# A change to a kernel

A Trainium2 kernel in raw Bass. Each change is traced through the code before it is run; then its result is given, and at the end why.

## The inputs

From the reference program:

~~~python
kernel_name = 'mk_seq_postln_d2_jaxref_r8_1ad02a'
~~~

The reference program's inputs, by name, type and shape:

~~~text
L0_attn_x: float32 [4, 512, 256]
L0_attn_Wq: float32 [256, 256]
L0_attn_Wk: float32 [256, 256]
L0_attn_Wv: float32 [256, 256]
L0_attn_Wo: float32 [256, 256]
L0_attn_Wb: float32 [256, 16]
L0_ffn_amp_w: float32 [256, 256]
L0_ffn_amp_b: float32 [256]
L0_ffn_ph_w: float32 [256, 256]
L0_ffn_ph_b: float32 [256]
L0_ffn_ent_w: float32 [2, 256, 1024]
L0_ffn_ent_b: float32 [2, 1024]
L0_ffn_ent_pw: float32 [2, 1024, 256]
L0_ffn_ent_pb: float32 [2, 256]
L0_ffn_path_w: float32 [2, 2, 256, 256]
L0_ffn_path_b: float32 [2, 2, 256]
L0_ffn_phase: float32 [2, 2, 256]
L0_ffn_ln3_g: float32 [2, 256]
L0_ffn_ln3_b: float32 [2, 256]
L0_ffn_ln4_g: float32 [2, 256]
L0_ffn_ln4_b: float32 [2, 256]
L1_attn_c_attn_w: float32 [288, 256]
L1_attn_c_attn_b: float32 [288]
L1_attn_c_proj_w: float32 [256, 256]
L1_attn_c_proj_b: float32 [256]
L1_ffn_Wg: float32 [256, 8]
L1_ffn_W: float32 [8, 256, 256]
L1_ffn_b: float32 [8, 256]
~~~

## The kernel

This version passes the check below. Parts that the changes do not touch are left out, as marked.

~~~python
from contextlib import ExitStack
import numpy as np
import concourse.bass as bass
from concourse import mybir
ALU = mybir.AluOpType
ACT = mybir.ActivationFunctionType
AX = mybir.AxisListType
F32 = mybir.dt.float32
BF16 = mybir.dt.bfloat16
P = 128
B, N, D, H = 4, 512, 256, 16
HD = D // H
KD = D // P
R = 32
NT = N // R
G4 = 4
NG = NT // G4
HG = H // 4
CH = 16
EPS_L2, EPS_LN = 1e-6, 1e-5
SCALE = HD ** -0.5
SLOT = 32
NGRP = B * HG
E = 8
PI = float(np.pi)
class Ctx:
    pass
def semaphores(nc, ctx, prefix):
    held = []
    ctx.callback(lambda: (nc.clear_and_free_semaphores(held), nc.all_engine_barrier()))
    def sem(name):
        held.append(nc.alloc_semaphore(prefix + name))
        return held[-1]
    return sem
def bcast(ap, dims):
    return bass.AP(tensor=ap.tensor, offset=ap.offset, ap=[list(ap.ap[0])] + [list(d) for d in dims])
def rows_bcast(dram, offset, n):
    return bass.AP(tensor=dram.tensor, offset=dram.offset + offset, ap=[[0, P], [1, n]])
def phase_qkv(nc, g):
    with ExitStack() as ctx:
        sb = lambda n, s, d=F32: ctx.enter_context(nc.sbuf_tensor(n, s, d))
        sem = semaphores(nc, ctx, "")
        WC = 3 * D + H
        w = sb("l0_wqkvb", [P, KD, WC])
        xT = sb("l0_xT", [P, G4, KD, P])
        qk = g.QKR
        t1 = sb("rope_t1", [P, G4, 2 * D])
        t2 = sb("rope_t2", [P, G4, 2 * D])
        qp = sb("q_slot_rows", [P, G4, H, 32])
        QKT = [g.rows32k[:, 8 * 2 * D:].rearrange("p (x b i) -> p x b i", x=8, b=B), sb("q_kb_T", [P, 8, B, P])]
        cosT, sinT = sb("rope_cos", [P, NT, HD]), sb("rope_sin", [P, NT, HD])
        ss = sb("k_sumsq", [P, G4, H])
        ld_x, ld_w, ld_c = sem("x_loaded"), sem("w_loaded"), sem("consts_loaded")
        xT_ps, xT_sb = sem("xT_in_psum"), sem("xT_in_sbuf")
        qk_ps, v_ps, qk_sb, v_sb = sem("qk_in_psum"), sem("v_in_psum"), sem("qk_in_sbuf"), sem("v_in_sbuf")
        bexp, beta_ok = sem("beta_exp"), sem("beta_steps")
        pad_ok, cos_ok, sin_ok, rot_ok = sem("pads_filled"), sem("cos_product"), sem("sin_product"), sem("rotated")
        sq_ok, ss_ok, rs_ok, kn_ok, kb_ok, kr_ok = (sem("k_squared"), sem("k_sums"), sem("k_rsqrt"), sem("kn_rows"), sem("kb_slot_rows"), sem("k_rows"))
        heads_st = g.heads_st
        op_ps, kk_sb, qt_sb = sem("operandT_psum"), sem("kT_and_kbT_sbuf"), sem("qT_sbuf")
# ... lines 61 to 66 stand in the diff
                sp.dma_start(g.X[R * b:R * b + R, :, :], x_d[b].rearrange("(c i) d -> i c d", i=R)).then_inc(ld_x, 16)
            sp.dma_start(g.idf[:, :], g.ident_d).then_inc(ld_c, 16)
# ... lines 69 to 81 stand in the diff
                act.dma_start(w[:, :, j * D:(j + 1) * D], wd.rearrange("(k p) n -> p k n", p=P)).then_inc(ld_w, 16)
            act.dma_start(w[:, :, 3 * D:], g.Wb.rearrange("(k p) n -> p k n", p=P)).then_inc(ld_w, 16)
            def transposed(c):
                act.wait_ge(xT_ps, c + 1)
                if c >= G4:
                    act.wait_ge(v_ps, c - G4 + 1)
                nc.scalar.copy(xT[:, c % G4, :, :], ps[:, c % 2, 0:KD * P].rearrange("p (k m) -> p k m", k=KD)).then_inc(xT_sb, 1)
            def rows(c):
                act.wait_ge(qk_ps, c + 1)
                if c >= 8 and c % G4 == 0:
                    act.wait_ge(kn_ok, c // G4 - 1)
                nc.scalar.copy(qk[:, c % 8, :], ps[:, 2 + c % 2, :]).then_inc(qk_sb, 1)
            def operands(c):
                q, o = c // G4, c % G4 * R
                act.wait_ge(op_ps, 2 * c + 2)
                nc.scalar.copy(g.KT[:, :, c, :], ps[:, 6, :].rearrange("p (g m) -> p g m", g=HG)).then_inc(kk_sb, 1)
                if q >= 2 and c % G4 == 0:
                    act.wait_ge(heads_st[q % 2], 16 * 5 * (q // 2))
                nc.scalar.copy(QKT[q % 2][:, 4:8, :, o:o + R], ps[:, 6, :].rearrange("p (x b i) -> p x b i", x=4, b=B)).then_inc(kk_sb, 1)
            for q in range(NG + 1):
                for j in range(G4):
                    if q < NG:
                        transposed(q * G4 + j)
                        rows(q * G4 + j)
                if q < NG:
                    act.wait_ge(v_sb, (q + 1) * G4)
                    gs = slice(q * G4, (q + 1) * G4)
                    nc.scalar.activation(g.beta[:, gs, :], g.beta[:, gs, :], ACT.Exp, scale=-1.0).then_inc(bexp, 1)
                if q >= 1:
                    for j in range(G4):
                        operands((q - 1) * G4 + j)
                if q >= 1:
                    act.wait_ge(kn_ok, q)
                    nc.scalar.copy(g.VK[:, (q - 1) * G4:q * G4, :, HD:2 * HD], g.KBP[:, (q - 1) * G4:q * G4, :, 0:HD]).then_inc(kr_ok, 1)
                if q < NG:
# ... lines 117 to 122 stand in the diff
            nc.vector.memset(g.eps[:, 1:2], EPS_L2).then_inc(pad_ok, 1)
            nc.vector.memset(qp[:, :, :, :], 0.0).then_inc(pad_ok, 1)
            def evac(c):
                dve.wait_ge(v_ps, c + 1)
                nc.vector.tensor_copy(g.VK[:, c, :, 0:HD], ps[:, 4 + c % 2, 0:D].rearrange("p (h e) -> p h e", h=H))
                nc.vector.tensor_copy(g.beta[:, c, :], ps[:, 4 + c % 2, D:D + H]).then_inc(v_sb, 1)
            def group(q):
                gs = slice(q * G4, (q + 1) * G4)
                rs = slice(q % 2 * G4, q % 2 * G4 + G4)
                be = g.beta[:, gs, :]
                dve.wait_ge(bexp, q + 1)
                nc.vector.tensor_scalar(be, be, 0.5, 0.5, ALU.mult, ALU.add).then_inc(beta_ok, 1)
                dve.wait_ge(qk_sb, (q + 1) * G4)
                if q == 0:
                    dve.wait_ge(ld_c, 48)
                else:
                    dve.wait_ge(rot_ok, 2 * q)
                t1v = t1[:, :, :].rearrange("p c (h e) -> p c h e", e=HD)
                qv = qk[:, rs, :].rearrange("p c (h e) -> p c h e", e=HD)
                cv = bcast(cosT[:, gs, :], [[HD, G4], [0, 2 * H], [1, HD]])
                nc.vector.tensor_tensor(t1v, qv, cv, ALU.mult).then_inc(cos_ok, 1)
                dve.wait_ge(beta_ok, 2 * q + 1)
                nc.vector.reciprocal(be, be).then_inc(beta_ok, 1)
                dve.wait_ge(sq_ok, q + 1)
                if q:
                    dve.wait_ge(kn_ok, q)
                nc.vector.tensor_reduce(ss[:, :, :], t2[:, :, D:].rearrange("p c (h e) -> p c h e", e=HD), AX.X, ALU.add).then_inc(ss_ok, 1)
                dve.wait_ge(sin_ok, 4 * (q + 1))
                dve.wait_ge(cos_ok, q + 1)
                nc.vector.tensor_tensor(qk[:, rs, D:], t1[:, :, D:], t2[:, :, D:], ALU.add).then_inc(rot_ok, 1)
                dve.wait_ge(rs_ok, 2 * q + 1)
                nc.vector.reciprocal(ss[:, :, :], ss[:, :, :]).then_inc(rs_ok, 1)
                dve.wait_ge(pad_ok, 3)
                if q:
                    dve.wait_ge(op_ps, 2 * q * G4 - 1)
                nc.vector.tensor_tensor(qp[:, :, :, HD:2 * HD], t1v[:, :, 0:H, :], t2[:, :, 0:D].rearrange("p c (h e) -> p c h e", e=HD), ALU.add).then_inc(rot_ok, 1)
            def q_operands(c):
                q, o = c // G4, c % G4 * R
                dve.wait_ge(op_ps, 2 * c + 1)
                if q >= 2 and c % G4 == 0:
                    dve.wait_ge(heads_st[q % 2], 16 * 5 * (q // 2))
                nc.vector.tensor_copy(QKT[q % 2][:, 0:4, :, o:o + R], ps[:, 7, :].rearrange("p (x b i) -> p x b i", x=4, b=B)).then_inc(qt_sb, 1)
            for q in range(NG + 1):
                if q < NG:
                    for j in range(G4):
                        evac(q * G4 + j)
                if q >= 1:
                    for j in range(G4):
                        q_operands((q - 1) * G4 + j)
                if q < NG:
                    group(q)
        @block.gpsimd
        def _(pool):
            def group(q):
                gs = slice(q * G4, (q + 1) * G4)
                rs = slice(q % 2 * G4, q % 2 * G4 + G4)
                qv = qk[:, rs, :].rearrange("p c (h e) -> p c h e", e=HD)
                t2v = t2[:, :, :].rearrange("p c (h e) -> p c h e", e=HD)
                pool.wait_ge(qk_sb, (q + 1) * G4)
                if q:
                    pool.wait_ge(rot_ok, 2 * q)
                nc.gpsimd.tensor_tensor(t2[:, :, D:], qk[:, rs, D:], qk[:, rs, D:], ALU.mult).then_inc(sq_ok, 1)
                for h in (0, H):
                    if h:
                        pool.wait_ge(ss_ok, q + 1)
                    for lo, hi in ((0, 8), (8, 0)):
                        sv = bcast(sinT[:, gs, lo:lo + 8], [[HD, G4], [0, H], [1, 8]])
                        nc.gpsimd.tensor_tensor(t2v[:, :, h:h + H, lo:lo + 8], qv[:, :, h:h + H, hi:hi + 8], sv, ALU.mult).then_inc(sin_ok, 1)
                pool.wait_ge(rs_ok, 2 * q + 2)
                pool.wait_ge(rot_ok, 2 * q + 1)
                kv = qk[:, rs, D:].rearrange("p c (h e) -> p c h e", e=HD)
                nc.gpsimd.tensor_tensor(g.KBP[:, gs, :, 0:HD], kv, bcast(ss[:, :, :], [[H, G4], [1, H], [0, HD]]), ALU.mult).then_inc(kn_ok, 1)
                pool.wait_ge(kn_ok, q + 1)
                pool.wait_ge(beta_ok, 2 * q + 2)
                nc.gpsimd.tensor_tensor(g.KBP[:, gs, :, HD:2 * HD], g.KBP[:, gs, :, 0:HD], bcast(g.beta[:, gs, :], [[H, G4], [1, H], [0, HD]]), ALU.mult).then_inc(kb_ok, 1)
            pool.wait_ge(ld_c, 48)
            for q in range(NG):
                group(q)
        @block.tensor
        def _(pe):
# ... lines 203 to 210 left out
            def project(c):
# ... lines 212 to 220 left out
                for k in range(KD):
                    last = nc.tensor.matmul(ps[:, 4 + c % 2, 0:D + H], xT[:, c % G4, k, :], w[:, k, 2 * D:], start=(k == 0), stop=(k == KD - 1))
                last.then_inc(v_ps, 1)
            def operands(c):
                q, j = c // G4, c % G4
                def heads(n, src):
                    for x in range(HG):
                        last = nc.tensor.transpose(ps[:, 6 + n % 2, x * P:(x + 1) * P], src[:, 4 * x:4 * x + 4, :].rearrange("p h e -> p (h e)"), g.idf[:, :])
# ... lines 229 to 234 left out
                if c >= 1:
                    pe.wait_ge(kk_sb, 2 * c)
# ... lines 237 to 245 left out
            for j in range(G4):
                operands((NG - 1) * G4 + j)
def phase_delta(nc, g):
# ... lines 249 to 251 left out
    with ExitStack() as both:
        sb = lambda n, s, d=F32: both.enter_context(nc.sbuf_tensor(n, s, d))
        VA = sb("v_new", [P, NV, H, 2 * HD])
        IS = sb("eye_and_state", [P, 2, B, 2, 2, HD])
        eye, minus, half = sb("slot_eye", [P, 2 * HD]), sb("slot_minus_one", [P, 2]), sb("half_rows", [P, 2])
        delta_blocks(nc, g, ps, UW, VA, IS, eye, minus, half)
        delta_scan(nc, g, ps, UW, VA, IS, minus, half, NV, NB2)
def delta_blocks(nc, g, ps, UW, VA, IS, eye, minus, half):
    with ExitStack() as ctx:
        sb = lambda n, s, d=F32: ctx.enter_context(nc.sbuf_tensor(n, s, d))
        sem = semaphores(nc, ctx, "")
        AT = g.AT
        L = sb("block_A", [P, CH, H, CH])
        T = sb("block_inv", [P, CH, H, CH])
        tmp = sb("update", [P, 64 * CH])
        bl, bh = sb("block_beta", [P, CH, H]), sb("block_beta_by_slot", [P, CH, H])
        ND, NQ = 3, NT // 4
        TD = [t.rearrange("p (c x h i) -> p c x h i", c=2, x=2 * B, h=H) for t in (g.rows32k[:, 0:2 * P * H], g.rows32k[:, 2 * P * H:4 * P * H],
                                                                                  L[:, :, :, :].rearrange("p j h i -> p (j h i)"))]
        gram_ps, l_ok, bl_ok, bh_ok, la_ok, t_init, t_step = (sem("gram_psum"), sem("block_A_loaded"), sem("block_beta_loaded"), sem("block_beta_sorted"),
# ... lines 272 to 274 left out
        ld, start_ok = sem("chain_consts_loaded"), sem("chain_start")
        td_zero, td_ld, uw_ps = sem("inv_diagonals_zeroed"), [sem(f"inv_diagonal_loaded{i}") for i in range(ND)], sem("uw_psum")
        block = ctx.enter_context(nc.Block())
        def diagonal(copy, c, b):
            r = slice(R * b, R * b + R)
            src = ps[r, 4 * (c % 2):4 * (c % 2) + 4, :].rearrange("p j (q m) -> p j q m", q=HG)[:, :, :, R * b:R * b + R].rearrange("p j q (f m) -> p j q f m", f=2)
            return copy(AT[r, c, :, :, :, :].rearrange("p f j q m -> p j q f m"), src)
        def uw_rows(copy, c):
            return copy(UW[:, :, c, :], ps[:, c % 4, :].rearrange("p (q m) -> p q m", q=HG))
        def load_blocks(eng, q, hf):
            eng.wait_ge(gram_st[q], 16)
            for b in range(B):
                p0 = 2 * NT * b + 8 * q + hf
                src = bass.AP(tensor=g.gram_d.tensor, offset=((R * b + CH * hf) * NT + 4 * q) * 2 * CH * H + hf * CH * H,
                              ap=[[2 * CH * H, 4], [NT * 2 * CH * H, CH], [1, CH * H]])
                eng.dma_start(L[p0:p0 + 7:2, :, :, :].rearrange("p j h i -> p j (h i)"), src).then_inc(l_ok, 16)
        def load_inverse(eng, n, hf):
            if n < ND:
                eng.wait_ge(td_zero, 1 if n < 2 else 2)
            else:
                eng.wait_ge(uw_ps, 2 * (n - ND) + 2)
            eng.wait_ge(inv_st, 16)
            for b in range(B):
                r0, p0 = R * b + CH * hf, 2 * NT * b + 4 * n + hf
                src = bass.AP(tensor=g.inv_d.tensor, offset=p0 * CH * CH * H, ap=[[CH * H, CH], [2 * CH * CH * H, 2], [1, CH * H]])
                eng.dma_start(TD[n % ND][r0:r0 + CH, :, 2 * b + hf, :, :].rearrange("p c h i -> p c (h i)"), src).then_inc(td_ld[n % ND], 16)
        @block.tensor
        def _(pe):
            for c in range(NT):
# ... lines 304 to 306 left out
                for gq in range(HG):
                    for j in range(4):
                        kt = g.KT[SLOT * j:SLOT * j + HD, gq, c, :]
                        last = nc.tensor.matmul(ps[:, 4 * (c % 2) + j, gq * P:(gq + 1) * P], kt, kt, start=True, stop=True)
                last.then_inc(gram_ps, 1)
            for i in range(2):
                pe.wait_ge(at_ok[i], 2 * NT)
            for c in range(NT):
                n = c // 2
                if c % 2 == 0:
                    pe.wait_ge(td_ld[n % ND], 16 * 8 * (n // ND + 1))
                if c >= 4:
                    pe.wait_ge(uw_ok[c % 2], c // 2 - 1)
                for gq in range(HG):
                    for j in range(4):
                        last = nc.tensor.matmul(ps[SLOT * j:SLOT * j + SLOT, c % 4, gq * P:(gq + 1) * P], g.VK[:, c, 4 * gq + j, :],
                                                TD[n % ND][:, c % 2, :, HG * j + gq, :], start=True, stop=True)
                last.then_inc(uw_ps, 1)
        @block.vector
        def _(dve):
            dve.wait_ge(g.heads_st[0], 16 * 5 * NG // 2)
            for c in range(NT):
                dve.wait_ge(gram_ps, c + 1)
                for b in range(2):
                    diagonal(nc.vector.tensor_copy, c, b).then_inc(at_ok[0], 1)
            dve.wait_ge(l_ok, 16 * 2 * B * NQ)
            dve.wait_ge(bh_ok, 1)
            for j in range(0, CH, 4):
                lj = L[:, j:j + 4, :, j + 1:].rearrange("p j h i -> p (j h) i")
                nc.vector.tensor_tensor(lj, lj, bcast(bh[:, j:j + 4, :], [[1, 4 * H], [0, CH - 1 - j]]), ALU.mult).then_inc(la_ok, 1)
            dve.wait_ge(t_init, CH + 1)
            for j in range(CH - 1):
                n_m, n_i = j + 1, CH - 1 - j
                t = bcast(tmp[:, :], [[H * n_i, n_m], [n_i, H], [1, n_i]])
                a = bcast(L[:, j, :, j + 1:], [[0, n_m], [CH, H], [1, n_i]])
                tj = bcast(T[:, 0:1, :, j:j + 1], [[H * CH, n_m], [CH, H], [0, n_i]])
                ti = T[:, 0:n_m, :, j + 1:]
                if j == 0:
                    dve.wait_ge(la_ok, CH // 4)
                if j:
                    dve.wait_ge(t_step, 2 * j)
                nc.vector.tensor_tensor(t, a, tj, ALU.mult).then_inc(t_step, 1)
                dve.wait_ge(t_step, 2 * j + 1)
                nc.vector.tensor_tensor(ti, ti, t, ALU.subtract).then_inc(t_step, 1)
            for c in range(0, NT, 2):
                dve.wait_ge(uw_ps, c + 1)
                uw_rows(nc.vector.tensor_copy, c).then_inc(uw_ok[0], 1)
        @block.scalar
        def _(act):
            act.wait_ge(g.heads_st[0], 16 * 5 * NG // 2)
            for c in range(NT):
                act.wait_ge(gram_ps, c + 1)
                for b in range(2, B):
                    diagonal(nc.scalar.copy, c, b).then_inc(at_ok[1], 1)
                if c % 4 == 3 and c > 3:
                    load_blocks(act, c // 4 - 1, 1)
            load_blocks(act, NQ - 1, 1)
            for n in range(ND):
                load_inverse(act, n, 1)
            for c in range(1, NT, 2):
                act.wait_ge(uw_ps, c + 1)
                uw_rows(nc.scalar.copy, c).then_inc(uw_ok[1], 1)
                if c // 2 + ND < NT // 2:
                    load_inverse(act, c // 2 + ND, 1)
        @block.gpsimd
        def _(pool):
            for i in range(2):
                pool.wait_ge(g.heads_st[i], 16 * 5 * NG // 2)
            nc.gpsimd.memset(T[:, :, :, :], 0.0).then_inc(t_init, 1)
            pool.wait_ge(t_init, 1)
            for m in range(CH):
                nc.gpsimd.memset(T[:, m, :, m], 1.0).then_inc(t_init, 1)
            pool.wait_ge(bl_ok, 16 * 2 * B)
            nc.gpsimd.tensor_copy(bh[:, :, :].rearrange("p i (j q) -> p i j q", j=4), bl[:, :, :].rearrange("p i (q j) -> p i j q", j=4)).then_inc(bh_ok, 1)
            nc.gpsimd.memset(VA[:, :, :, :], 1.0).then_inc(start_ok, 1)
            pool.wait_ge(ld, 48)
            for f in range(2):
                for q in range(2):
                    nc.gpsimd.tensor_copy(IS[:, f, :, :, q, :], bcast(eye[:, :], [[0, B], [HD, 2], [1, HD]])).then_inc(start_ok, 1)
            pool.wait_ge(l_ok, 16 * 2 * B * NQ)
            nc.gpsimd.memset(g.rows32k[:, :], 0.0).then_inc(td_zero, 1)
            pool.wait_ge(t_step, 2 * (CH - 1))
            nc.gpsimd.memset(L[:, :, :, :], 0.0).then_inc(td_zero, 1)
        @block.sync
        def _(sp):
            sp.wait_ge(g.beta_st, 16)
            for b in range(B):
                for hf in range(2):
                    src = bass.AP(tensor=g.beta_d.tensor, offset=(R * b + CH * hf) * NT * H, ap=[[H, NT], [NT * H, CH], [1, H]])
                    p0 = 2 * NT * b + hf
                    sp.dma_start(bl[p0:p0 + 2 * NT - 1:2, :, :], src).then_inc(bl_ok, 16)
            sp.dma_start(eye[:, :], g.chain_d[:, 0:2 * HD]).then_inc(ld, 16)
            sp.dma_start(minus[:, :], g.chain_d[:, 2 * HD:2 * HD + 2]).then_inc(ld, 16)
            sp.dma_start(half[:, :], g.chain_d[:, 2 * HD + 2:2 * HD + 4]).then_inc(ld, 16)
            for q in range(NQ):
                for i in range(2):
                    sp.wait_ge(at_ok[i], 8 * (q + 1))
                sp.dma_start(g.gram_d[:, 4 * q:4 * q + 4, :], AT[:, 4 * q:4 * q + 4, :, :, :, :].rearrange("p c f j q m -> p c (f j q m)")).then_inc(gram_st[q], 16)
                if q:
                    load_blocks(sp, q - 1, 0)
            load_blocks(sp, NQ - 1, 0)
            sp.wait_ge(t_step, 2 * (CH - 1))
            sp.dma_start(g.inv_d[:, :], T[:, :, :, :].rearrange("p m h i -> p (m h i)")).then_inc(inv_st, 16)
            for n in range(NT // 2):
                load_inverse(sp, n, 0)
            sp.wait_ge(ld, 48)
def delta_scan(nc, g, ps, UW, VA, IS, minus, half, NV, NB2):
    with ExitStack() as ctx:
        sem = semaphores(nc, ctx, "")
        mask_ld, ones_ok = sem("mask_loaded"), sem("ones_rows")
        g.maskq = g.forever.enter_context(nc.sbuf_tensor("mask_q_rows", [P, N], F32, side="right"))
        g.QS, g.KS = (g.ring.enter_context(nc.sbuf_tensor(n, [P, g.NS, HG, N], F32, side="right")) for n in ("q_heads", "kb_heads"))
        is_ok, vn_ps, vn_ok, su_ps = ([sem(f"{n}{f}") for f in range(2)] for n in ("eye_and_state", "v_new_psum", "v_new_rows", "state_psum"))
        va_out = [sem(f"v_new_stored{i}") for i in range(NV)]
        block = ctx.enter_context(nc.Block())
        VO = 2 * 2 * HD
        @block.tensor
        def _(pe):
            for s in range(NB2):
                c = s // 2
                for f in range(2):
                    if s:
                        pe.wait_ge(is_ok[f], 2 * s)
                    for q in range(2):
                        for x in range(2):
                            for b in range(B):
                                last = nc.tensor.matmul(ps[R * b:R * b + R, 4 * f + x, VO + 2 * HD * q:VO + 2 * HD * (q + 1)],
                                                        UW[64 * x:64 * x + 64, 2 * f + q, c, R * b:R * b + R], IS[64 * x:64 * x + 64, f, b, :, q, :], start=True, stop=True)
                    last.then_inc(vn_ps[f], 1)
                if s + 1 < NB2:
                    for f in range(2):
                        pe.wait_ge(vn_ok[f], s + 1)
                        for q in range(2):
                            for x in range(2):
                                h0 = 4 * (2 * f + q) + 2 * x
                                for b in range(B):
                                    last = nc.tensor.matmul(ps[64 * x:64 * x + 64, 4 * f + b, 0:VO].rearrange("p (j q e) -> p j q e", j=2, q=2)[:, :, q, :],
                                                            g.KBP[R * b:R * b + R, c, h0:h0 + 2, :].rearrange("p h e -> p (h e)"), VA[R * b:R * b + R, s % NV, h0:h0 + 2, 0:HD],
                                                            start=True, stop=True)
                        last.then_inc(su_ps[f], 1)
        @block.vector
        def _(dve):
            for s in range(1, NB2):
                for f in range(2):
                    if s > 1:
                        dve.wait_ge(is_ok[f], 2 * s - 2)
                    dve.wait_ge(su_ps[f], s)
                    for j in range(2):
                        st = IS[:, f, :, j, :, :].rearrange("p b q e -> p b (q e)")
                        nc.vector.scalar_tensor_tensor(out=st, in0=ps[:, 4 * f:4 * f + 4, 2 * HD * j:2 * HD * (j + 1)], scalar=minus[:, j:j + 1], in1=st,
                                                       op0=ALU.mult, op1=ALU.add).then_inc(is_ok[f], 1)
        @block.scalar
        def _(act):
            for s in range(NB2):
                for f in range(2):
                    act.wait_ge(vn_ps[f], s + 1)
                    if s >= NV:
                        act.wait_ge(va_out[s % NV], 16 * B * (s // NV))
                    nc.scalar.activation(VA[:, s % NV, 8 * f:8 * f + 8, 0:HD].rearrange("p (q x j) e -> p q x j e", q=2, x=2),
                                         ps[:, 4 * f:4 * f + 2, VO:2 * VO].rearrange("p x (q j e) -> p q x j e", q=2, j=2), ACT.Copy,
                                         scale=half[:, s % 2:s % 2 + 1]).then_inc(vn_ok[f], 1)
        @block.gpsimd
        def _(pool):
            nc.gpsimd.memset(g.KS[:, :, :, :], 1.0).then_inc(ones_ok, 1)
            for i in range(2):
                pool.wait_ge(g.heads_st[i], 16 * 5 * NG // 2)
            pool.wait_ge(ones_ok, 1)
            for b in range(g.NS):
                pool.wait_ge(vn_ok[1], (25, NB2 - 1, NB2)[b])
                load_heads(pool, g, b)
        @block.sync
        def _(sp):
            sp.dma_start(g.maskq[:, :], g.maskq_d).then_inc(mask_ld, 16)
            for s in range(NB2):
                c, hf = s // 2, s % 2
                for f in range(2):
                    sp.wait_ge(vn_ok[f], s + 1)
                for b in range(B):
                    i0, r0 = R * (c % 4) + CH * hf, R * b + CH * hf
                    sp.dma_start(g.VN[i0:i0 + CH, b, c // 4, :], VA[r0:r0 + CH, s % NV, :, :].rearrange("p h e -> p (h e)")).then_inc(va_out[s % NV], 16)
            for i in range(NV):
                sp.wait_ge(va_out[i], 16 * B * len(range(i, NB2, NV)))
            sp.wait_ge(mask_ld, 16)
# ... lines 490 to 505 left out
def load_heads(eng, g, b):
    s = b % g.NS
    for x, dst, r0, n in [(0, g.QS, 0, P)] + [(1, g.KS, SLOT * j + HD, HD) for j in range(4)]:
        eng.dma_start(dst[r0:r0 + n, s, :, :], g.heads_d[x, r0:r0 + n].rearrange("p (x b n) -> p x b n", x=HG, b=B)[:, :, b, :]).then_inc(g.heads_ld[b], 16)
def phase_attention(nc, g, name, OT, QT, KT, streamed, max_row, va):
    with ExitStack() as ctx:
        sb = lambda n, s, d=F32: ctx.enter_context(nc.sbuf_tensor(f"{name}_{n}", s, d))
# ... lines 513 to 527 left out
        def _(sp):
            if streamed:
                for b in range(g.NS, B):
                    sp.wait_ge(e_ps, 2 * UNITS * HG * (b - g.NS + 1))
                    load_heads(sp, g, b)
        @block.tensor
        def _(pe):
            def scoresT(G, u, i, part):
                b, gq, j = G // HG, G % HG, 2 * (u % 2) + i
# ... lines 537 to 545 left out
                r = slice(SLOT * j, SLOT * j + SLOT)
# ... lines 547 to 549 left out
            def rows(G, u, i, part):
                b, gq, j = G // HG, G % HG, 2 * (u % 2) + i
# ... lines 552 to 558 left out
                r = slice(SLOT * j, SLOT * j + SLOT)
# ... lines 560 to 567 left out
            def pv(G, kb, o):
                b, gq = G // HG, G % HG
# ... lines 570 to 574 left out
                for j in range(4):
                    last = nc.tensor.matmul(ps[SLOT * j:SLOT * j + SLOT, PV_BANK, kb * P:N], va(b, kb, 4 * gq + j), PT[:, G % 2, j, o:o + w], start=(kb == 0), stop=(kb == 3))
# ... lines 577 to 596 left out
        def _(dve):
            nc.vector.memset(mx[:, :, :, :], 0.0).then_inc(zero_ok, 1)
            dve.wait_ge(zero_ok, 1)
            for n, (G, u) in enumerate(ROW_ORDER):
                b, gq = G // HG, G % HG
                dve.wait_ge(row_ps, n + 1)
                if u < UNITS:
                    h0 = 2 * (u % 2)
                    for t, o in ROWS[u]:
                        w = (t + 1) * P
                        for i in range(2):
                            out = mx[:, G % 2, t, SLOT * (h0 + i) + max_row:SLOT * (h0 + i) + max_row + 1]
# ... lines 609 to 616 left out
        def _(act):
            def out_group(G):
                b, gq = G // HG, G % HG
                act.wait_ge(pv_ok, G + 1)
                nc.scalar.copy(OT[:, gq, :, R * b:R * b + R], ps[:, PV_BANK, :].rearrange("p (c i) -> p c i", c=NT)).then_inc(ot_sb, 1)
# ... lines 622 to 642 left out
class LayerNorm:
    def __init__(self, nc, ctx, name, eps):
        self.nc = nc
        sb = lambda n, s: ctx.enter_context(nc.sbuf_tensor(f"{name}_{n}", s, F32))
# ... lines 647 to 680 left out
def phase_out_proj(nc, g, name, OT, load_w, bias):
    with ExitStack() as ctx:
        sb = lambda n, s, d=F32: ctx.enter_context(nc.sbuf_tensor(f"{name}_{n}", s, d))
        sem = semaphores(nc, ctx, f"{name}_")
        ps = g.ps
        rec = sb("inv_sum", [P, 2, H])
        on = sb("heads", [P, 2, D])
# ... lines 688 to 698 left out
        def _(pe):
            def rows(c):
                if c >= 2:
                    pe.wait_ge(on_ok, c - 1)
                for q in range(HG):
# ... lines 704 to 730 left out
        def _(dve):
            def heads(c):
# ... lines 733 to 735 left out
                v = ps[:, c % 2, :].rearrange("p (h e) -> p h e", h=H)
                nc.vector.reciprocal(rec[:, c % 2, :], v[:, :, HD]).then_inc(rec_ok, 1)
                dve.wait_ge(rec_ok, c + 1)
                nc.vector.tensor_tensor(on[:, c % 2, :].rearrange("p (h e) -> p h e", h=H), v[:, :, 0:HD],
                                        bcast(rec[:, c % 2, :], [[1, H], [0, HD]]), ALU.mult).then_inc(on_ok, 1)
# ... lines 741 to 775 left out
def alloc_ffn_weights(nc, g, ctx):
    F4 = 4 * D
    sb = lambda n, s: ctx.enter_context(nc.sbuf_tensor(f"wt_{n}", s, F32))
# ... lines 779 to 799 left out
def phase_weights(nc, g):
    F4 = 4 * D
    KF = F4 // P
    with ExitStack() as ctx:
        sb = lambda n, s, d=F32: ctx.enter_context(nc.sbuf_tensor(f"wt_{n}", s, d))
# ... lines 805 to 808 left out
        ld, ldp = g.ffn_ld, g.phase_ld
# ... lines 810 to 816 left out
        def _(dve):
            p0, p1 = ph[:, 0, :], ph[:, 1, :]
# ... lines 819 to 825 left out
            step(nc.vector.tensor_scalar(kk[:, :], p0, 1.0 / (2 * PI), None, ALU.mult))
# ... lines 827 to 831 left out
            for cc in (c1, c2, c3):
                step(nc.vector.scalar_tensor_tensor(out=p0, in0=kk[:, :], scalar=-cc, in1=p0, op0=ALU.mult, op1=ALU.add))
            step(nc.vector.tensor_scalar(p0, p0, 3.1415925, -3.1415925, ALU.min, ALU.max))
            step(nc.vector.scalar_tensor_tensor(out=p1, in0=p0, scalar=-1.0, in1=p0, op0=ALU.mult, op1=ALU.min))
            step(nc.vector.tensor_scalar(p1, p1, PI / 2, None, ALU.add))
            dve.wait_ge(sin_ok, 1)
            step(nc.vector.tensor_tensor(p0, p0, p1, ALU.add))
            dve.wait_ge(ld, 16 * NLD)
            for l in range(2):
                mod = [p0[:, (2 * l + q) * D:(2 * l + q + 1) * D] for q in range(2)]
# ... lines 842 to 844 left out
            step(nc.vector.tensor_tensor(pb[:, :], pb[:, :], p0, ALU.mult))
# ... lines 846 to 864 left out
        def _(pe):
            pe.wait_ge(ld, 16 * NLD)
# ... lines 867 to 887 left out
def phase_ffn(nc, g):
    with ExitStack() as ctx:
        sb = lambda n, s, d=F32: ctx.enter_context(nc.sbuf_tensor(f"ffn_{n}", s, d))
# ... lines 891 to 907 left out
        def _(pe):
            def xpose(n):
                if n >= 2:
                    pe.wait_ge(t_sb, n - 1)
                if n < NT:
                    src = g.X[:, n, :]
                elif n < 2 * NT:
                    pe.wait_ge(h0_ok, 2 * ((n - NT) // G4 + 1))
                    src = Hh[:, n - NT, :]
                else:
                    pe.wait_ge(h_ok, n - 2 * NT + 1)
                    src = Hh[:, n % NT, :]
                for k in range(KD):
                    last = nc.tensor.transpose(ps[:, n % 2, k * P:(k + 1) * P], src[:, k * P:(k + 1) * P], g.idf[:, :])
# ... lines 922 to 945 left out
        def _(act):
# ... lines 947 to 958 left out
            for q in range(NG):
# ... lines 960 to 964 left out
            for q in range(NG):
# ... lines 966 to 980 left out
        def _(dve):
# ... lines 982 to 985 left out
            for q in range(NG):
# ... lines 987 to 1024 left out
        def _(pool):
            for q in range(NG):
# ... lines 1027 to 1053 left out
def load_l1_qkv(sp, g):
# ... lines 1055 to 1063 left out
    for j in range(4):
        for x in range(HG + 1):
            o = HD * (4 * x + j) if x < HG else D
            sp.dma_start(g.qk_bias[SLOT * j:SLOT * j + HD, x:x + 1], bass.AP(tensor=cb.tensor, offset=o, ap=[[1, HD], [1, 1]])).then_inc(g.l1_ld, 16)
    sp.dma_start(g.v_bias[:, :], rows_bcast(cb, D + HD, HD)).then_inc(g.l1_ld, 16)
    sp.dma_start(g.cpb[:, :], rows_bcast(d["L1_attn_c_proj_b"], 0, D)).then_inc(g.l1_ld, 16)
L1_LOADS = 5 + 4 * (HG + 1) + 2
def phase_l1_qkv(nc, g):
    with ExitStack() as ctx:
        sb = lambda n, s, d=F32: ctx.enter_context(nc.sbuf_tensor(f"l1q_{n}", s, d))
# ... lines 1074 to 1076 left out
        wq, wv = sb("c_attn_slotsT", [P, KD, HG + 1, 4, SLOT]), sb("c_attn_vT", [P, KD, HD])
        xT = sb("xT", [P, KD, B, N])
        ld = g.l1_ld
# ... lines 1080 to 1082 left out
        NU = (HG + 1) * B
        @block.tensor
        def _(pe):
            pe.wait_ge(ld, 16 * L1_LOADS)
            for j in range(5):
# ... lines 1088 to 1090 left out
                for k in range(KD):
                    src = ca[0:n, j, k * P:(k + 1) * P] if j < 3 else cp[:, j - 3, k * P:(k + 1) * P]
                    last = nc.tensor.transpose(ps[:, j % 2, k * P:k * P + n], src, g.idf[0:n, 0:n])
# ... lines 1094 to 1102 left out
            for b in range(B):
# ... lines 1104 to 1108 left out
            for u in range(NU):
                b, x = u // (HG + 1), u % (HG + 1)
# ... lines 1111 to 1116 left out
        def _(act):
            act.wait_ge(pad_ok, 1)
            for j in range(5):
                act.wait_ge(w_ps, j + 1)
                src = ps[:, j % 2, 0:KD * P].rearrange("p (k m) -> p k m", k=KD)
                if j < 2:
                    nc.scalar.copy(wq[:, :, 2 * j:2 * j + 2, :, 0:HD].rearrange("p k x j e -> p k (x j) e"), src.rearrange("p k (h e) -> p k h e", e=HD)).then_inc(w_sb, 1)
                elif j == 2:
                    nc.scalar.copy(wq[:, :, HG, :, 0:HD], bass.AP(tensor=src.tensor, offset=src.offset, ap=[list(src.ap[0]), [P, KD], [0, 4], [1, HD]]))
                    nc.scalar.copy(wv[:, :, :], src[:, :, HD:2 * HD]).then_inc(w_sb, 2)
                else:
                    nc.scalar.copy(g.cpT[:, :, (j - 3) * P:(j - 2) * P], src).then_inc(w_sb, 1)
            for c in range(NT):
                act.wait_ge(t_ps, c + 1)
                nc.scalar.copy(xT[:, :, :, c * R:(c + 1) * R], ps[:, 2 + c % 2, 0:KD * P].rearrange("p (k b i) -> p k b i", k=KD, b=B)).then_inc(t_sb, 1)
            for u in range(NU):
                b, x = u // (HG + 1), u % (HG + 1)
                act.wait_ge(q_ps, u + 1)
                dst = g.QT1[:, x, b, :] if x < HG else g.KT1[:, b, :]
# ... lines 1136 to 1143 left out
def phase_moe(nc, g):
    with ExitStack() as ctx:
        sb = lambda n, s, d=F32: ctx.enter_context(nc.sbuf_tensor(f"moe_{n}", s, d))
# ... lines 1147 to 1153 left out
        order = sb("order", [P, E])
# ... lines 1155 to 1166 left out
        def _(sp):
            for c in range(NT):
                sp.wait_ge(ln.y_ok, c + 1)
                for b in range(B):
                    sp.dma_start(g.out[b, c * R:(c + 1) * R, :], g.X[R * b:R * b + R, c, :]).then_inc(st, 16)
            sp.wait_ge(st, 16 * B * NT)
        @block.tensor
        def _(pe):
# ... lines 1175 to 1205 left out
            for q in range(NG):
# ... lines 1207 to 1211 left out
            pe.wait_ge(ct_sb, NG)
# ... lines 1213 to 1217 left out
        def _(act):
# ... lines 1219 to 1223 left out
            for q in range(NG):
# ... lines 1225 to 1280 left out
def program(nc, g, upto=99):
    with ExitStack() as ctx:
        sb = lambda n, s, d=F32: ctx.enter_context(nc.sbuf_tensor(n, s, d))
# ... lines 1284 to 1290 left out
        g.heads_st = [ctx.enter_context(nc.semaphore(f"heads_stored{i}")) for i in range(2)]
        g.beta_st = ctx.enter_context(nc.semaphore("beta_stored"))
        g.heads_ld = [ctx.enter_context(nc.semaphore(f"heads_loaded{i}")) for i in range(B)]
        g.ring = ExitStack()
        rows32k = g.rows32k = sb("rows_32k", [P, NT * 2 * D])
        g.QKR = rows32k[:, :].rearrange("p (c n) -> p c n", c=NT)
        g.AT = rows32k[:, :].rearrange("p (c f j q m) -> p c f j q m", c=NT, f=2, j=4, q=HG)
        g.VN = rows32k[:, :].rearrange("p (b k n) -> p b k n", b=B, k=4)
        with ExitStack() as c2:
            sb2 = lambda n, s, d=F32: c2.enter_context(nc.sbuf_tensor(n, s, d))
            g.VK = sb2("v_and_k_rows", [P, NT, H, 2 * HD])
            g.KBP = sb2("kb_slot_rows", [P, NT, H, SLOT])
            g.KT = sb2("kT", [P, HG, NT, P])
            g.beta = sb2("beta", [P, NT, H])
# ... lines 1305 to 1311 left out
        g.qk_bias, g.v_bias = sb("qk_bias", [P, HG + 1]), sb("v_bias", [P, HD])
        g.l1_ld, g.ffn_ld, g.phase_ld = (ctx.enter_context(nc.semaphore(n)) for n in ("l1_params_loaded", "ffn_params_loaded", "ffn_phase_loaded"))
        with ExitStack() as c2:
            OT = c2.enter_context(nc.sbuf_tensor("l0_heads_out", [P, HG, NT, P], F32))
# ... lines 1316 to 1340 left out
        with ExitStack() as c2:
            sb2 = lambda n, s, d=F32: c2.enter_context(nc.sbuf_tensor(n, s, d))
            OT = sb2("l1_heads_out", [P, HG, NT, P])
            g.cpT, g.VA1 = sb2("c_projT", [P, KD, D]), sb2("v1_rows", [P, B * 4, 2 * HD])
            with ExitStack() as c3:
                g.QT1 = c3.enter_context(nc.sbuf_tensor("l1_q_heads", [P, HG, B, N], F32, side="right"))
                g.KT1 = c3.enter_context(nc.sbuf_tensor("l1_k_heads", [P, B, N], F32, side="right"))
# ... lines 1348 to 1361 left out
def consts():
    low = np.float32(-3e38)
    q, k = np.arange(P)[:, None], np.arange(P)[None, :]
    slot, slot_head = np.arange(P)[:, None] % SLOT, np.arange(P)[:, None] // SLOT
# ... lines 1366 to 1369 left out
    lay = lambda a: np.ascontiguousarray(np.tile(a.reshape(NT, R, HD).transpose(1, 0, 2), (B, 1, 1)), dtype=np.float32)
    return {
        "ident": np.eye(P, dtype=np.float32),
        "maskq": np.concatenate([np.zeros((P, N - P), np.float32), np.where(k > q, low, np.float32(0))], 1),
        "chain": np.concatenate([np.where((slot < HD) & (slot_head % 2 == head) & (slot == col), 1, 0), np.where((slot_head % 2 == np.arange(2)[None, :]) & (slot >= HD), -1, 0),
                                 np.arange(P)[:, None] % R // CH == np.arange(2)[None, :]], 1).astype(np.float32),
        "ones": np.ones((1, N), np.float32),
        "slot_one": np.tile((np.arange(P)[:, None] % SLOT == HD) & (np.arange(HG + 1)[None, :] == HG), 1).astype(np.float32),
# ... lines 1378 to 1383 left out
def build(nc, arrays, upto=99):
# ... lines 1385 to 1388 left out
    g.ident_d, g.maskq_d, g.slot_one_d, g.chain_d, g.ones_d, g.cos_d, g.sin_d = (d[n] for n in ("ident", "maskq", "slot_one", "chain", "ones", "cos", "sin"))
    g.out = nc.dram_tensor("out_0_dram", (B, N, D), F32, kind="ExternalOutput").ap()
    scratch = lambda n, s, t: nc.dram_tensor(n, s, t, kind="Internal").ap()
    g.heads_d = scratch("heads_scratch", (2, P, HG * B * N), F32)
    g.gram_d, g.inv_d = scratch("gram_scratch", (P, NT, 2 * CH * H), F32), scratch("inverse_scratch", (P, CH * H * CH), F32)
    g.beta_d = scratch("beta_scratch", (P, NT * H), F32)
# ... lines 1395 to 1404 left out
~~~

## The check

Each version is built for the chip and then run in the instruction-level simulator with its race detector on. The run must end, and the outputs must be finite and agree with the reference within bounds. A version can fail by a data race, a semaphore race, a deadlock, NaN or inf, wrong values, a read of memory that it has not written, or a refusal by the build. The simulator fills memory that was never written with NaN and refuses most reads of bytes that still belong to an earlier tile.

## Change 1, to the kernel above

~~~diff
--- before.py
+++ after.py
@@ -61,6 +61,9 @@
         ps = g.ps
         x_d = g.x_in
         block = ctx.enter_context(nc.Block())
+        def store_heads(eng, q, x, r0, n):
+            eng.dma_start(g.heads_d[x, r0:r0 + n].rearrange("p (x b n) -> p (x b) n", x=HG, b=B)[:, :, q * P:(q + 1) * P],
+                          QKT[q % 2][r0:r0 + n, 4 * x:4 * x + 4, :, :].rearrange("p x b n -> p (x b) n")).then_inc(heads_st[q % 2], 16)
         @block.sync
         def _(sp):
             for b in range(B):
@@ -69,13 +72,14 @@
             sp.dma_start(cosT[:, :, :], g.cos_d).then_inc(ld_c, 16)
             sp.dma_start(sinT[:, :, :], g.sin_d).then_inc(ld_c, 16)
             for q in range(NG):
+                if q == NG - 1:
+                    sp.wait_ge(beta_ok, 2 * NG)
+                    sp.dma_start(g.beta_d, g.beta[:, :, :].rearrange("p c h -> p (c h)")).then_inc(g.beta_st, 16)
                 sp.wait_ge(qt_sb, G4 * (q + 1))
+                store_heads(sp, q, 0, 0, P)
                 sp.wait_ge(kk_sb, 2 * G4 * (q + 1))
-                for x, r0, n in [(0, 0, P)] + [(1, SLOT * j + HD, HD) for j in range(4)]:
-                    sp.dma_start(g.heads_d[x, r0:r0 + n].rearrange("p (x b n) -> p (x b) n", x=HG, b=B)[:, :, q * P:(q + 1) * P],
-                                 QKT[q % 2][r0:r0 + n, 4 * x:4 * x + 4, :, :].rearrange("p x b n -> p (x b) n")).then_inc(heads_st[q % 2], 16)
-            sp.wait_ge(beta_ok, 2 * NG)
-            sp.dma_start(g.beta_d, g.beta[:, :, :].rearrange("p c h -> p (c h)")).then_inc(g.beta_st, 16)
+                for j in range(4 if q < NG - 1 else 2):
+                    store_heads(sp, q, 1, SLOT * j + HD, HD)
         @block.scalar
         def _(act):
             for j, wd in enumerate((g.Wq, g.Wk, g.Wv)):
@@ -117,6 +121,9 @@
                     act.wait_ge(ss_ok, q + 1)
                     act.wait_ge(pad_ok, 3)
                     nc.scalar.activation(ss[:, :, :], ss[:, :, :], ACT.Sqrt, bias=g.eps[:, 1:2]).then_inc(rs_ok, 1)
+            act.wait_ge(kk_sb, 2 * G4 * NG)
+            for j in (2, 3):
+                store_heads(act, NG - 1, 1, SLOT * j + HD, HD)
         @block.vector
         def _(dve):
             nc.vector.memset(g.eps[:, 0:1], EPS_LN).then_inc(pad_ok, 1)
~~~

### Trace

1. The hunks, in diff order.
 - Hunk 1 adds `store_heads(eng, q, x, r0, n)`. It reads `QKT[q % 2]`, writes `g.heads_d` and adds 16 to `heads_st[q % 2]`.
 - Hunk 2 (sync) moves the `g.beta_d` store, with `beta_ok` and `beta_st`, to the top of trip q = 3. It issues the q-row store right after the `qt_sb` wait, then after the `kk_sb` wait issues four kb stores (two for q = 3).
 - Hunk 3 (scalar) adds `act.wait_ge(kk_sb, 2 * G4 * NG)` and the stores j = 2, 3 of q = 3, from the scalar queue.

2. Constants: NT = 512/32 = 16, G4 = 4, NG = 4, HG = 4, SLOT = 32, HD = 16. `QKT[0]` is columns 4096..8191 of `rows_32k`. `QKT[1]` is the tensor `q_kb_T`, [128, 8, 4, 128] fp32, which is 16384 bytes per partition and belongs to the ExitStack of `phase_qkv`.

3. Helper operands. For x = 0, r0 = 0, n = 128 the source is blocks 0:4. For x = 1, r0 = 32j + 16, n = 16 it is blocks 4:8. Both sides have shape [n, 16, 128]. The DMA is SBUF to DRAM without cast or transpose, which the scalar queue may issue. The helper is defined before both users run, and `heads_st` is bound earlier. Legal.

4. Are the increments complete? Trips q = 0, 1, 2 give 1 + 4 = 5 stores, or 80. Trip q = 3 gives 1 + 2 on sync and 2 on scalar, again 80. `heads_st[0]` gets q = 0 and 2, `heads_st[1]` gets q = 1 and 3, and each ends at 160 = `16 * 5 * NG // 2`. The counts match the later waits.

5. Does the earlier q-row store read finished rows? `sp.wait_ge(qt_sb, G4 * (q + 1))` waits for 4, 8, 12, 16, and Vector adds one per `q_operands(c)` copy into blocks 0:4. At q = 3 all 16 are done. The kb rows are blocks 4:8, written by the scalar copy that adds the second `kk_sb` of each c. The waits 8, 16, 24, 32 cover them, and scalar's own wait for 32 covers j = 2, 3. Reads after writes are ordered.

6. Can the earlier q-row store falsely meet a wait for 80? At q = 2 both engines wait `heads_st[0]` >= 80 before overwriting `QKT[0]`. Sync issues the new q-row store only after `qt_sb` reaches 12. That needs Vector's copies at c = 8..11, behind Vector's own wait for 80. So all five q = 0 stores have landed before any q = 2 increment starts. If scalar reaches its wait late and sees 96, the value 80 was already complete. The same holds at q = 3 for `heads_st[1]`. No ambiguity.

7. Can the moved beta store block? Sync at q = 3 waits `beta_ok` >= 8. Vector adds two per `group(q)`, so the eighth is the reciprocal in `group(3)`. It needs `bexp` 4, `qk_sb` 16 and `rot_ok` 6. Those come from scalar's trip q = 3 and earlier work, and none waits for a store of q = 3. `group(3)` precedes the last `q_operands`. The waits on stores of q = 1 (`heads_st[1]` >= 80) are fed by stores already issued in trip 1. No cycle. Beta is final after the eighth step, so its data is right.

8. What did the old order of the stores carry into the next phase? Before, the beta store was the last DMA on sync. Now `beta_st` can reach 16 before the stores of q = 3 are even issued. Nothing in `phase_qkv` waits for the stores of q = 3 to land. The callback clears only `held` semaphores and runs an engine barrier. Here sync and scalar can pass that barrier while a DMA they issued still reads. So `q_kb_T` is released while these reads may be in flight, and each first writer of its bytes in `phase_delta` needs an order.

9. Where do those bytes go? Offsets are taken from the common base, in declaration order. In `phase_qkv`: `w` 2*784*4 = 6272, `xT` 4096, `t1`, `t2`, `qp` 8192 each, so `q_kb_T` spans 34944..51328. Blocks 4:8, which the kb stores read, span 43136..51328.

10. In `phase_delta` the allocation of `UW` and the value of NV are left out. `UW` has the indexing of `g.KT`, [P, HG, NT, P]. A separate 32 KiB beside X (16), `rows_32k`, `VK`, `KBP`, `KT` (128 together), L, T and `tmp` (36) would total 212 KiB, above the about 208 usable in the Trainium skill's SBUF page. So `UW` takes no new space there. `VA` is 2048*NV, `IS` 2048, the constants about 144, `L` 16384, `T` 16384, `tmp` 4096, then `bl` 1024. `bl` starts near 39056 + 2048*NV: 45200 for NV = 3, 47248 for NV = 4, 49296 for NV = 5. In `delta_scan` the right side holds 2 KiB of mask plus two head buffers of 8 KiB*NS; the three-entry tuple indexed by `range(g.NS)` allows NS = 3, so 50 KiB. That leaves room for NV of about 4. `bl` then lies inside 43136..51328.

11. Who orders the write of `bl` after the scalar stores' reads? Sync runs only `sp.wait_ge(g.beta_st, 16)`, then eight `sp.dma_start(bl[p0:p0 + 2 * NT - 1:2, :, :], src)`, which fill all 128 partitions. The scalar stores read partitions 80..95 and 112..127 in the same column range. `beta_st` says nothing about them. Pool waits for both `heads_st` before it writes `T`, but sync does not wait for Pool. Vector and scalar wait only `heads_st[0]`. No wait on `heads_st[1]` lies between the scalar stores and the `bl` loads.

12. Does queue position help? In the old form the kb stores and the `bl` loads shared the sync queue, with the beta store and the wait on it between them. Now j = 2, 3 sit on the scalar queue, and the beta store precedes them. The Trainium skill's DMA page states that nothing orders DMAs across the 16 engines and that only the completion semaphore does. Even a checker lenient about one queue has no edge between two queues.

13. Other reuse. `T` and `VA` are written by Pool behind both `heads_st` waits; `tmp` is written after `t_init`, which Pool raises later still. `load_heads` reads `heads_d` behind Pool's waits for 160, so the DRAM side is covered. `QKT[0]` in `rows_32k` is behind `heads_st[0]` >= 160.

14. Weighing: counts, operands and the progress of both queues close. The open point is the scalar-queue read of `q_kb_T` against the sync-queue write of `bl`, a write after read with no semaphore between. It rests on a layout reconstructed with NV and the exact base unseen, but every NV from 2 to 5 puts `bl` on the stored tensor. The forecast is a data race reported at the start of `delta_blocks`.

Verdict before the run: it fails with a data race (chance of passing: 27 in 100).

### Result

The version failed with a data race.

~~~text
RaceCondition: Single-core race (core 0)
WRITE(block_beta) without proper synchronization with prior op READ(q_kb_T) that updates heads_stored1 to 112, but this WRITE only waited on heads_stored1 >= 80. Both are SDMA packets (numbered per (queue, engine) ring, over the whole run, in the order their producers registered them): prior is packets on HWDGE queue of SP (qSPDynamicHW) engines 0,1,2,3,4,5,6,7,8,9,10,11,12,13,14,15 (#24 on engine 0); current is packets on HWDGE queue of SP (qSPDynamicHW) engines 0,1,2,3,4,5,6,7,8,9,10,11,12,13,14,15 (#26 on engine 0): the two DMAs spray these bytes over their engines differently (or the simul [cut]
Prior Instruction I-85 :  SP DMACopy wait:S[kT_and_kbT_sbuf]>=32 out=[dt.float32@heads_scratch_set+1180032:[[512, 256], [1, 1], [1, 128]]] in=[dt.float32@q_kb_T_set+67584:[[4096, 16], [128, 16], [1, 128]]] queue=qSPDynamicHW mode=Copy oob_is_err=True cce_op=AluOpType.bypass single_packet=False ant_dge_precooked=False  update:S[heads_stored1]+=16
Current Instruction I-1716 :  SP DMACopy wait:S[beta_stored]>=16 out=[dt.float32@block_beta_set:[[512, 16], [16, 16], [1, 16]]] in=[dt.float32@beta_scratch_set:[[16, 16], [256, 16], [1, 16]]] queue=qSPDynamicHW mode=Copy oob_is_err=True cce_op=AluOpType.bypass single_packet=False ant_dge_precooked=False  update:S[block_beta_loaded]+=16
~~~

## Trying a fix

Steps 8 and 11 found this missing order. The prior reader is sync's own j = 0 store of q = 3 (partitions 16..31, target 112), not a scalar store. The `bl` load cleared only `heads_stored1` >= 80. Sync needs the full 160, covering both queues.

~~~diff
--- before.py
+++ after.py
@@ -398,4 +398,5 @@
         def _(sp):
             sp.wait_ge(g.beta_st, 16)
+            sp.wait_ge(g.heads_st[1], 16 * 5 * NG // 2)
             for b in range(B):
                 for hf in range(2):
~~~

`heads_st[1]` gets ten stores in all, five for q = 1 and five for q = 3, so 160 means that every read of `q_kb_T` has ended before sync writes `bl`, `eye`, `minus` or `half`. All ten are issued in `phase_qkv`, so the wait cannot deadlock. Scalar's loads of `L` follow sync's gram stores and inherit the order. A second reuse hidden by this one, in the left-out layout, remains a small risk. Chance of passing: 90 in 100.

The patched version passed the check.

The run confirms that waiting for 160 on `heads_st[1]` removes the race; the patched version was not run on a chip. The patch cures the fault for the stores on both queues and keeps all three hunks of the change. It gives up any overlap of the `bl`, `eye`, `minus` and `half` loads with the `q_kb_T` stores still in flight.

## Why change 1 failed

The rule is from the Trainium skill's DMA page: when a later descriptor completes, earlier ones of the same queue and engine have finished reading. In the passing kernel the beta store followed all head stores on SP, over all 16 engines, so `sp.wait_ge(g.beta_st, 16)` covered these reads. Issued ahead of them, it covers none of the q = 3 stores.

A chip can be harmed. Each DMA has sixteen partitions for 16 engines; with one each in order, partition 16's read and its overwrite fall on different engines, which the DMA page leaves unordered; `heads_d` could receive beta bytes. Not run on a chip.

The trace in hindsight. Step 8 decided it: "`beta_st` can reach 16 before the stores of q = 3 are even issued"; step 11 added the missing `heads_st[1]` wait.

Step 14 is false in naming the open point as "the scalar-queue read of `q_kb_T`": the reported read is on SP, the same queue as the load. Step 12's queue split is therefore not needed for the failure. The scalar stores also lack an order against the loads, but the run stopped at the SP pair; the patched version's single wait covers both.

Steps 9 and 10 rested on a reconstructed layout with NV, the base and `UW` unseen; their sums recount correctly (34944, 39056), and the message confirms that `block_beta` overlaps `q_kb_T`.

To carry over. When a DMA whose semaphore the next phase waits on is moved ahead of other DMAs on its queue, check which earlier reads its completion covered, and whether a later writer of that released SBUF still waits for those stores, or for another completion that comes after their reads.
